# Layer 3 attention: the last image's softmax division and the last pair's gated output move to the vector engine, and the split of the negated maxima moves one unit earlier

A Trainium2 kernel in raw Bass, reviewed for correctness before it was run.

## The reference

~~~python
import numpy as np
import jax
import jax.numpy as jnp
def _softmax(x, axis=-1):
    return jax.nn.softmax(x, axis=axis)
def _gelu(x):
    return jax.nn.gelu(x, approximate=True)
def _silu(x):
    return jax.nn.silu(x)
def _sigmoid(x):
    return jax.nn.sigmoid(x)
def _layernorm(x, axis=-1, eps=1e-05):
    m = jnp.mean(x, axis=axis, keepdims=True)
    v = jnp.var(x, axis=axis, keepdims=True)
    return (x - m) / jnp.sqrt(v + eps)
def _scatter_add(tgt, idx, src, axis=0):
    return tgt.at[idx].add(src)
def _segment_sum(src, seg, n):
    return jax.ops.segment_sum(src, seg, n)
kernel_name = 'mk_conv_preact_d4_conv_nchw256_r4_baff97'
def setup_inputs(seed: int=0):
    np.random.seed(seed)
    _w = jnp.asarray
    def _rec_inputs():
        import jax
        import jax.numpy as jnp
        _gk = jax.random.key(seed)
        x = -0.0002023 + 1 * jax.random.normal(jax.random.fold_in(_gk, 1), (32, 64, 28, 28), jnp.float32)
        return x
    x = _rec_inputs()
    def _L0_conv_setup():
        import jax, jax.numpy as jnp
        import numpy as np
        from jax import lax
        B, CIN, H, W = (32, 64, 28, 28)
        COUT, KS, KEXP = (64, 3, 4)
        HIDDEN = int(CIN * 0.25)
        key = jax.random.key(seed)
        k1, k2, k3, k4 = jax.random.split(key, 4)
        x = jax.random.normal(k1, (B, CIN, H, W), dtype=jnp.float32)
        fc1_w = jax.random.normal(k2, (HIDDEN, CIN), dtype=jnp.float32) * np.float32(np.sqrt(2.0 / CIN))
        fc2_w = jax.random.normal(k3, (KEXP * COUT, HIDDEN), dtype=jnp.float32) * np.float32(np.sqrt(2.0 / HIDDEN))
        fc2_b = jnp.zeros((KEXP * COUT,), dtype=jnp.float32)
        he_std = np.float32(np.sqrt(2.0) * (CIN * KS * KS) ** (-0.5))
        weight = jax.random.normal(k4, (KEXP, COUT, CIN, KS, KS), dtype=jnp.float32) * he_std
        return {'x': x, 'fc1_w': fc1_w, 'fc2_w': fc2_w, 'fc2_b': fc2_b, 'weight': weight}
    _L0_conv_all = _L0_conv_setup()
    _L0_conv_in = {k: v for k, v in _L0_conv_all.items() if k in ('fc1_w', 'fc2_w', 'fc2_b', 'weight')}
    del _L0_conv_all
    def _L1_conv_setup():
        import jax, jax.numpy as jnp
        import numpy as np
        W_BIT = 2
        PS_BIT = 8
        IC = 64
        OC = 64
        K = 3
        N_XBAR = 144
        STRIDE = 1
        PAD = 1
        NUM_IC = min(IC, N_XBAR // (K * K))
        GROUPS = IC // NUM_IC
        QP_W = 2 ** W_BIT - 1
        QN_PS = -2 ** (PS_BIT - 1)
        QP_PS = 2 ** (PS_BIT - 1) - 1
        def lsq(v, s, qn, qp):
            vs = jnp.clip(v / s, qn, qp)
            vbar = vs + jax.lax.stop_gradient(jnp.round(vs) - vs)
            return vbar * s
        def conv2d(x, w):
            return jax.lax.conv_general_dilated(x, w, window_strides=(STRIDE, STRIDE), padding=((PAD, PAD), (PAD, PAD)), dimension_numbers=('NCHW', 'OIHW', 'NCHW'))
        key = jax.random.key(seed)
        k1, k2, k3, k4, k5 = jax.random.split(key, 5)
        x = jax.random.normal(k1, (16, IC, 56, 56), dtype=jnp.float32)
        weight = jax.random.normal(k2, (OC, IC, K, K), dtype=jnp.float32) * 0.05
        w_scale = jax.random.uniform(k3, (GROUPS,), dtype=jnp.float32) * 0.04 + 0.01
        ps_scale_p = jax.random.uniform(k4, (GROUPS,), dtype=jnp.float32) * 0.05 + 0.02
        ps_scale_n = jax.random.uniform(k5, (GROUPS,), dtype=jnp.float32) * 0.05 + 0.02
        return {'x': x, 'weight': weight, 'w_scale': w_scale, 'ps_scale_p': ps_scale_p, 'ps_scale_n': ps_scale_n}
    _L1_conv_all = _L1_conv_setup()
    _L1_conv_in = {k: v for k, v in _L1_conv_all.items() if k in ('weight', 'w_scale', 'ps_scale_p', 'ps_scale_n')}
    del _L1_conv_all
    def _L2_conv_setup():
        import jax, jax.numpy as jnp
        import numpy as np
        HEIGHT = 32
        WIDTH = 32
        def dct_filter(n: int) -> jnp.ndarray:
            v = jnp.arange(n, dtype=jnp.float32)[:, None]
            j = jnp.arange(n, dtype=jnp.float32)[None, :]
            f = jnp.cos(jnp.pi * (0.5 + j) * v / n) / jnp.sqrt(jnp.float32(n))
            scale = jnp.where(v != 0, jnp.sqrt(jnp.float32(2.0)), jnp.float32(1.0))
            return f * scale
        key = jax.random.key(seed)
        x = jax.random.normal(key, (16, 64, HEIGHT, WIDTH), dtype=jnp.float32)
        return {'x': x}
    _L2_conv_all = _L2_conv_setup()
    _L2_conv_in = {k: v for k, v in _L2_conv_all.items() if k in ()}
    del _L2_conv_all
    def _L3_conv_setup():
        import jax, jax.numpy as jnp
        import numpy as np
        N_GROUPS = 32
        N_HEADS = 4
        D_K = 16
        EPS = 1e-05
        key = jax.random.key(seed)
        ks = jax.random.split(key, 7)
        B, C, H, W = (16, 64, 32, 32)
        hd = N_HEADS * D_K
        x = jax.random.normal(ks[0], (B, C, H, W), dtype=jnp.float32)
        w_proj = jax.random.normal(ks[1], (3 * hd, C), dtype=jnp.float32) * (1.0 / np.sqrt(C))
        b_proj = jnp.zeros((3 * hd,), dtype=jnp.float32)
        gn_w = jnp.ones((C,), dtype=jnp.float32)
        gn_b = jnp.zeros((C,), dtype=jnp.float32)
        w_out = jax.random.normal(ks[2], (C, hd), dtype=jnp.float32) * (1.0 / np.sqrt(hd))
        b_out = jnp.zeros((C,), dtype=jnp.float32)
        return {'x': x, 'w_proj': w_proj, 'b_proj': b_proj, 'gn_w': gn_w, 'gn_b': gn_b, 'w_out': w_out, 'b_out': b_out}
    _L3_conv_all = _L3_conv_setup()
    _L3_conv_in = {k: v for k, v in _L3_conv_all.items() if k in ('w_proj', 'b_proj', 'gn_w', 'gn_b', 'w_out', 'b_out')}
    del _L3_conv_all
    return {'x': x, 'L0_conv_fc1_w': _L0_conv_in['fc1_w'], 'L0_conv_fc2_w': _L0_conv_in['fc2_w'], 'L0_conv_fc2_b': _L0_conv_in['fc2_b'], 'L0_conv_weight': _L0_conv_in['weight'], 'L1_conv_weight': _L1_conv_in['weight'], 'L1_conv_w_scale': _L1_conv_in['w_scale'], 'L1_conv_ps_scale_p': _L1_conv_in['ps_scale_p'], 'L1_conv_ps_scale_n': _L1_conv_in['ps_scale_n'], 'L3_conv_w_proj': _L3_conv_in['w_proj'], 'L3_conv_b_proj': _L3_conv_in['b_proj'], 'L3_conv_gn_w': _L3_conv_in['gn_w'], 'L3_conv_gn_b': _L3_conv_in['gn_b'], 'L3_conv_w_out': _L3_conv_in['w_out'], 'L3_conv_b_out': _L3_conv_in['b_out']}
def reference(x, L0_conv_fc1_w, L0_conv_fc2_w, L0_conv_fc2_b, L0_conv_weight, L1_conv_weight, L1_conv_w_scale, L1_conv_ps_scale_p, L1_conv_ps_scale_n, L3_conv_w_proj, L3_conv_b_proj, L3_conv_gn_w, L3_conv_gn_b, L3_conv_w_out, L3_conv_b_out):
    import jax
    import jax.numpy as jnp
    def _L0_conv_ref(x, fc1_w, fc2_w, fc2_b, weight):
        import jax, jax.numpy as jnp
        import numpy as np
        from jax import lax
        B, CIN, H, W = (32, 64, 28, 28)
        COUT, KS, KEXP = (64, 3, 4)
        HIDDEN = int(CIN * 0.25)
        pooled = jnp.mean(x, axis=(2, 3))
        h = jax.nn.relu(pooled @ fc1_w.T)
        y = (h @ fc2_w.T + fc2_b).reshape(B, KEXP, COUT)
        prob = jax.nn.softmax(y / jnp.sqrt(jnp.float32(HIDDEN)), axis=1)
        agg_w = jnp.einsum('bko,koihw->boihw', prob, weight)
        def conv1(xi, wi):
            return lax.conv_general_dilated(xi[None], wi, window_strides=(1, 1), padding=((1, 1), (1, 1)), dimension_numbers=('NCHW', 'OIHW', 'NCHW'))[0]
        out = jax.vmap(conv1)(x, agg_w)
        return out
    def _L1_conv_ref(x, weight, w_scale, ps_scale_p, ps_scale_n):
        import jax, jax.numpy as jnp
        import numpy as np
        W_BIT = 2
        PS_BIT = 8
        IC = 64
        OC = 64
        K = 3
        N_XBAR = 144
        STRIDE = 1
        PAD = 1
        NUM_IC = min(IC, N_XBAR // (K * K))
        GROUPS = IC // NUM_IC
        QP_W = 2 ** W_BIT - 1
        QN_PS = -2 ** (PS_BIT - 1)
        QP_PS = 2 ** (PS_BIT - 1) - 1
        def lsq(v, s, qn, qp):
            vs = jnp.clip(v / s, qn, qp)
            vbar = vs + jax.lax.stop_gradient(jnp.round(vs) - vs)
            return vbar * s
        def conv2d(x, w):
            return jax.lax.conv_general_dilated(x, w, window_strides=(STRIDE, STRIDE), padding=((PAD, PAD), (PAD, PAD)), dimension_numbers=('NCHW', 'OIHW', 'NCHW'))
        B, _, H, W = x.shape
        xg = x.reshape(B, GROUPS, NUM_IC, H, W)
        wg = weight.reshape(OC, GROUPS, NUM_IC, K, K)
        s_w = w_scale[:, None, None, None, None]
        wg_t = jnp.transpose(wg, (1, 0, 2, 3, 4))
        wq_p = lsq(jax.nn.relu(wg_t), s_w, 0, QP_W)
        wq_n = lsq(jax.nn.relu(-wg_t), s_w, 0, QP_W)
        xg_t = jnp.transpose(xg, (1, 0, 2, 3, 4))
        vconv = jax.vmap(conv2d, in_axes=(0, 0))
        psum_p = vconv(xg_t, wq_p)
        psum_n = vconv(xg_t, wq_n)
        s_p = ps_scale_p[:, None, None, None, None]
        s_n = ps_scale_n[:, None, None, None, None]
        out_p = jnp.sum(lsq(psum_p, s_p, QN_PS, QP_PS), axis=0)
        out_n = jnp.sum(lsq(psum_n, s_n, QN_PS, QP_PS), axis=0)
        return out_p - out_n
    def _L2_conv_ref(x):
        import jax, jax.numpy as jnp
        import numpy as np
        HEIGHT = 32
        WIDTH = 32
        def dct_filter(n: int) -> jnp.ndarray:
            v = jnp.arange(n, dtype=jnp.float32)[:, None]
            j = jnp.arange(n, dtype=jnp.float32)[None, :]
            f = jnp.cos(jnp.pi * (0.5 + j) * v / n) / jnp.sqrt(jnp.float32(n))
            scale = jnp.where(v != 0, jnp.sqrt(jnp.float32(2.0)), jnp.float32(1.0))
            return f * scale
        B, C, H, W = x.shape
        Wx = dct_filter(W)
        Wy = dct_filter(H)
        y = jnp.einsum('bchw,vw->bchv', x, Wx)
        out = jnp.einsum('bchv,kh->bckv', y, Wy)
        return out
    def _L3_conv_ref(x, w_proj, b_proj, gn_w, gn_b, w_out, b_out):
        import jax, jax.numpy as jnp
        import numpy as np
        N_GROUPS = 32
        N_HEADS = 4
        D_K = 16
        EPS = 1e-05
        B, C, H, W = x.shape
        xg = x.reshape(B, N_GROUPS, C // N_GROUPS, H, W)
        mean = jnp.mean(xg, axis=(2, 3, 4), keepdims=True)
        var = jnp.var(xg, axis=(2, 3, 4), keepdims=True)
        xn = ((xg - mean) * jax.lax.rsqrt(var + EPS)).reshape(B, C, H, W)
        xn = xn * gn_w[None, :, None, None] + gn_b[None, :, None, None]
        xs = xn.reshape(B, C, H * W).transpose(0, 2, 1)
        qkv = (xs @ w_proj.T + b_proj).reshape(B, H * W, N_HEADS, 3 * D_K)
        q, k, v = jnp.split(qkv, 3, axis=-1)
        attn = jnp.einsum('bihk,bjhk->bijh', q, k) * D_K ** 0.5
        attn = jax.nn.softmax(attn, axis=2)
        h = jnp.einsum('bjhk,bijh->bihk', v, attn)
        h = h.reshape(B, H * W, N_HEADS * D_K)
        h = h @ w_out.T + b_out
        h = h * jax.nn.sigmoid(h)
        h = h + xs
        return h.transpose(0, 2, 1).reshape(B, C, H, W)
    def _gn(v, G=32, eps=1e-05):
        B_, C_, H_, W_ = v.shape
        g = v.reshape(B_, G, C_ // G, H_, W_)
        m = jnp.mean(g, axis=(2, 3, 4), keepdims=True)
        s = jnp.var(g, axis=(2, 3, 4), keepdims=True)
        return ((g - m) / jnp.sqrt(s + eps)).reshape(v.shape)
    def _ln_c(v, eps=1e-06):
        m = jnp.mean(v, axis=1, keepdims=True)
        s = jnp.var(v, axis=1, keepdims=True)
        return (v - m) / jnp.sqrt(s + eps)
    def _ln_t(v, eps=1e-05):
        m = jnp.mean(v, axis=-1, keepdims=True)
        s = jnp.var(v, axis=-1, keepdims=True)
        return (v - m) / jnp.sqrt(s + eps)
    def _to_tokens(v):
        B_, C_, H_, W_ = v.shape
        return v.reshape(B_, C_, H_ * W_).transpose(0, 2, 1)
    def _from_tokens(t, like):
        B_, C_, H_, W_ = like.shape
        return t.transpose(0, 2, 1).reshape(B_, C_, H_, W_)
    x = x + _L0_conv_ref(_gn(x), L0_conv_fc1_w, L0_conv_fc2_w, L0_conv_fc2_b, L0_conv_weight)
    x = x + _L1_conv_ref(_gn(x), L1_conv_weight, L1_conv_w_scale, L1_conv_ps_scale_p, L1_conv_ps_scale_n)
    x = x + _L2_conv_ref(_gn(x))
    x = x + _L3_conv_ref(_gn(x), L3_conv_w_proj, L3_conv_b_proj, L3_conv_gn_w, L3_conv_gn_b, L3_conv_w_out, L3_conv_b_out)
    return x
_drawn_inputs = setup_inputs
def setup_inputs(seed=0):
    import zlib
    import numpy as np
    out = dict(_drawn_inputs(seed))
    spreads = {'L0_conv_fc2_b': (0.0, 0.1),
     'L3_conv_b_proj': (0.0, 0.1),
     'L3_conv_gn_w': (1.0, 0.2),
     'L3_conv_gn_b': (0.0, 0.1),
     'L3_conv_b_out': (0.0, 0.377)}
    factors = {'L0_conv_fc1_w': 3.248, 'L0_conv_fc2_w': 3.045}
    for name, (base, spread) in spreads.items():
        noise = np.random.default_rng([zlib.crc32(name.encode()), seed]).standard_normal(out[name].shape)
        drawn = base * np.exp(spread * noise) if base else spread * noise
        out[name] = jnp.asarray(drawn.astype(out[name].dtype))
    for name, factor in factors.items():
        out[name] = (out[name] * factor).astype(out[name].dtype)
    return out
~~~

## The kernel before

This version passed the check below.

Parts that the change does not touch are left out, as marked.

~~~python
from contextlib import ExitStack
import numpy as np
import concourse.bass as bass
from concourse import mybir
B, C, H, W = 32, 64, 28, 28
T = H * W
NP = B // 2
HC = H // 2
CH = HC * W
BANK = 512
HID, KEXP = 16, 4
NG, GC = 4, 16
HP, WP = H + 2, W + 2
FLAT = HP * WP - 2
NH, DK = 4, 16
TT = 4 * W
NT = T // TT
NU = NT * NH
NW = NU // 2
QT = T // 128
QREST = T - QT * 128
NM = NH * QT + 1
DEN_ROWS = 28
EPS = 1e-5
MAGIC = 1.5 * 2.0**23
QN, QP, QW = -128.0, 127.0, 3.0
F32, BF16, F16 = mybir.dt.float32, mybir.dt.bfloat16, mybir.dt.float16
ALU = mybir.AluOpType
ACT = mybir.ActivationFunctionType
AX = mybir.AxisListType
FIELDS = [
# ... lines 32 to 37 left out
AT = {}
# ... lines 39 to 42 left out
PARAMS = _at
# ... lines 44 to 46 left out
ROWS_HM, ROWS_L, ROWS_ALL = DK * 6, DK * 7, DK * 7 + 2
def build(nc, x_in, params, w0_in, w1_in, out):
    ctx = ExitStack()
    with ctx:
        def sb(name, shape, dt=F32):
            return ctx.enter_context(nc.sbuf_tensor(name, shape, dt))
        def sem(name):
            return ctx.enter_context(nc.semaphore(name))
# ... lines 55 to 74 left out
        ARENA = 134 * 1024 // 4
# ... lines 76 to 92 left out
        PAD = HP * WP + 4
# ... lines 94 to 115 left out
        ks = [part([128, NH, T], BF16) for _ in range(4)]
        vs = [part([TT, NT, NH, 2 * DK]) for _ in range(4)]
        behind_vs = cut[0]
        probs = [part([TT, NH, CH]) for _ in range(2)]
        xs = part([128, T])
        q32 = part([128, T])
        k32 = part([128, T])
# ... lines 123 to 128 left out
        negm = part([NM, 2, 128], BF16)
        heads = [part([128, T]) for _ in range(4)]
        den_packed = part([NH * DEN_ROWS, T // DEN_ROWS])
        den_row = part([NH, T])
        den = part([128, T])
        q_bias = part([128, 1])
        half_b_out = part([128, 1])
        proj = part([128, T])
        gate = part([128, T])
        cut[0] = behind_vs
        xn2 = [part([128, T]) for _ in range(2)]
# ... lines 140 to 142 left out
        ps = ctx.enter_context(nc.psum_tensor("ps", [128, 8, BANK], F32))
        def two(bank, cols=CH, rows=slice(0, 128)):
            return ps[rows, bank:bank + 2, 0:cols]
        def halves(a):
            return a.rearrange("p (c n) -> p c n", c=2)
        def xp(p):
            return x[:, bass.ds(p, 1), :].rearrange("p a t -> p (a t)")
        def col(a, p):
# ... lines 151 to 188 left out
        s_e2 = {k: sem(f"s_e2_{k}") for k in (0, 2)}
        s_v2 = {k: sem(f"s_v2_{k}") for k in (1, 3)}
        s_split0 = sem("s_split0")
        s_ones = sem("s_ones")
        s_xs = sem("s_xs")
        s_pool = sem("s_pool")
        s_stack = [sem(f"s_stack{n}") for n in range(2)]
        s_first_k = sem("s_first_k")
        s_mrow = sem("s_mrow")
        s_s = sem("s_s")
        s_taken = sem("s_taken")
        s_pv = sem("s_pv")
        s_acc = sem("s_acc")
        s_packed = sem("s_packed")
        s_recip = sem("s_recip")
        s_row = sem("s_row")
        s_den = sem("s_den")
        s_head = sem("s_head")
        s_m = sem("s_m")
        s_mf = sem("s_mf")
        s_mx = sem("s_mx")
        s_negm = sem("s_negm")
        s_gate = sem("s_gate")
        s_done = sem("s_done")
        s_passed = {e: sem(f"s_passed_{e}".replace(".", "_"))
                    for e in (nc.sync.engine, nc.gpsimd.engine, nc.vector.engine)}
        s_init = sem("s_init")
        block = ctx.enter_context(nc.Block())
        AHEAD = 10
        NO_MAX = 0, 4, 22
        assert NU - len(NO_MAX) == NM
        def nth_max(u):
            return sum(k not in NO_MAX for k in range(u))
        def has_qk(s):
            return s % 2 == 1 and (s + 3) // 2 < NP
        def has_v(s):
            return s % 2 == 0 and (s + 2) // 2 < NP
        def has_out(s):
            return s % 2 == 0 and s >= 2
        def has_max(s, u):
            return u not in NO_MAX and s + 1 + (nth_max(u) + AHEAD) // NM < B
        U_Q, U_K, U_V, U_OUT = 2, 4, 4, 22
        U_RECIP = 9, 18
        U_LAST = [nth_max(u + 1) for u in range(NU)].index(NM - AHEAD)
        U_MT = U_LAST + 1
        U_NEGM = U_MT + 2
        def ring(s):
            for u in range(NU):
                yield u
                if u == U_Q and has_qk(s):
                    yield "q"
                if u == U_K and has_qk(s):
                    yield "k"
                if u == U_V and has_v(s):
                    yield "v"
                if u == U_OUT and has_out(s):
                    yield "out"
                if u == U_MT and s + 1 < B:
                    yield "mt"
        FIRST = ["q", "k", "v", "q", "k", "mt"]
        def at_ring(s, what):
            return len(FIRST) + sum(len(list(ring(t))) for t in range(s)) + list(ring(s)).index(what)
        BANK_ACC, BANK_MAX, MAX_BANKS = 4, 5, 3
        def weighed(u):
            return (u - 3) // 2 if u % 2 else None
        U_ACC0 = 2 * (NT - 1) + 3
        def max_units(s, u=0):
            return NM + AHEAD + NM * s + nth_max(u)
        def n_qk(s):
            return 2 + sum(has_qk(t) for t in range(s))
        def n_v(s):
            return 1 + sum(has_v(t) for t in range(s))
        def n_out(s):
            return sum(has_out(t) for t in range(s))
        MROW_DMAS = 2 * (NH + 1)
        STACK_DMAS = 6 * NH
        def stacked(im, n):
            return 16 * (STACK_DMAS * n - (STACK_DMAS // 2 if im == 0 else 0))
        def n_pool(s):
            return 9 * n_qk(s) - 8 + 2 * n_out(s)
        STEP_LOOP = 4, B // 4 - 2, 4
        PAIR_LOOP = 4, NP // 2 - 3, 2
        def l3_steps(step, eng):
            for s in range(4):
                step(s, None)
            with eng.Fori(0, STEP_LOOP[1]) as i:
                for j in range(4):
                    step(4 + j, i)
            for s in range(B - 4, B):
                step(s, None)
        def pair_steps(step, eng):
# ... lines 280 to 293 left out
        def _(sp):
# ... lines 295 to 323 left out
            def stack(im, s, i, k_too=True):
                to = (s + 3) % 4
                for h in range(NH):
                    r = im * C + h * DK
                    qp, kp = q_parts[r:r + DK, :, :], k_parts[r:r + DK, :, :]
                    for part in range(2):
                        rows = slice(part * 3 * DK, (part + 1) * 3 * DK)
                        sp.dma_start(qs[to][rows, h, :],
                                     qp[:, part:part + 1, :].to_broadcast([DK, 3, T])).then_inc(s_stack[im], 16)
                        if k_too:
                            sp.dma_start(ks[to][rows, h, :], kp[:, :, :]).then_inc(s_stack[im], 16)
# ... lines 335 to 352 left out
            def l3_dma(s, i):
                if s + 1 < B:
                    minus_max((s + 1) % 4, s, i)
                if has_qk(s):
                    wait_apart(sp, s_pool, lin(lambda t: n_pool(t) + 9, s, i, 4))
                    if s >= 1:
                        wait_apart(sp, s_s, lin(lambda t: at_ring(t, 0), s, i, 4))
# ... lines 360 to 364 left out
                if s % 2 == 1 and s >= 3:
                    p = (s - 3) // 2
                    wait_apart(sp, s_done, lin(lambda t: (t - 1) // 2, s, i, 4))
                    pr = p if i is None else 2 * i + p
                    sp.dma_start(out_dram[:, bass.ds(pr, 1), :].rearrange("c n t -> c (n t)"),
                                 xp(pr)).then_inc(s_out, 16)
            l3_steps(l3_dma, sp)
            sp.wait_ge(s_done, NP)
            sp.dma_start(out_dram[:, NP - 1, :], x[:, NP - 1, :]).then_inc(s_out, 16)
            sp.wait_ge(s_out, 16 * NP)
        @block.gpsimd
        def _(pool):
# ... lines 377 to 386 left out
            for g in range(NG):
                for sign, n0 in ((1.0, 0), (-1.0, 64)):
                    a = w1_raw[:, g, :, n0:n0 + 64]
                    last = nc.gpsimd.tensor_scalar(a, a, sign, 0.0, ALU.mult, ALU.max)
                link(last)
                a = w1_raw[:, g, :, :]
                link(nc.gpsimd.tensor_scalar(a, a, inv_sw[0:W1_ROWS, g:g + 1], QW, ALU.mult, ALU.min))
                link(nc.gpsimd.tensor_scalar(w1[:, g, :, :], a, MAGIC, MAGIC, ALU.add, ALU.subtract))
            nc.gpsimd.memset(magic[:, :], MAGIC).then_inc(s_w1q, 1)
            def low(p, i):
# ... lines 397 to 427 left out
            def add_xs(p):
                nc.gpsimd.tensor_tensor(xp(p), xp(p), xs[:, :], ALU.add).then_inc(s_pool, 1)
            pool.wait_ge(s_xs, 1)
            add_xs(0)
            pool.wait_ge(s_split0, 1)
            for h in range(NH):
                kp = k_parts[h * DK:(h + 1) * DK, :, :]
                for part in range(2):
                    pool.dma_start(ks[0][part * 3 * DK:(part + 1) * 3 * DK, h, :], kp).then_inc(s_first_k, 16)
                pool.dma_start(ks[0][ROWS_HM:ROWS_L, h, :], kp[:, 0, :]).then_inc(s_first_k, 16)
            pool.wait_ge(s_xs, 2)
# ... lines 439 to 442 left out
            split(lambda k: 2 + k, lambda k: 4 + k, lambda im: stacked(im, 1))
            def spread(img, n):
                wait_apart(pool, s_acc, n)
                pool.dma_start(den_packed[:, :], heads[img % 4][DK:128:2 * DK, :]).then_inc(s_packed, 16)
            def gather(n):
                wait_apart(pool, s_recip, n)
                pool.dma_start(den_row[:, :], den_packed[:, :]).then_inc(s_row, 16)
            def fan_out(n16, before):
                wait_apart(pool, s_row, n16)
                if not isinstance(before, int) or before > 0:
                    wait_apart(pool, s_head, before)
                src = den_row[:, :]
                (row, _), (step, cols) = list(src.ap)
                pool.dma_start(den[:, :], bass.AP(src.tensor, src.offset, [[row, NH], [0, 2 * DK], [step, cols]])
                               ).then_inc(s_den, 16)
            def divide(img, n16):
                a = heads[img % 4][:, :]
                pool.wait_ge(s_den, n16)
                nc.gpsimd.tensor_tensor(a, a, den[:, :], ALU.mult).then_inc(s_head, 1)
            def l3_pool(s, i):
                num = lin(lambda t: t, s, i, 4)
                num16 = lin(lambda t: 16 * t, s, i, 4)
                between = [lambda: spread(s - 1, lin(lambda t: 2 * t, s, i, 4)), lambda: gather(num), lambda: fan_out(num16, lin(lambda t: t - 1, s, i, 4))]
                if s == 0:
                    between = [lambda: None] * 3
                if has_qk(s):
                    p = (s + 3) // 2
                    wait_apart(pool, s_xs, lin(lambda t: n_qk(t) + 1, s, i, 4))
                    add_xs(p if i is None else 2 * i + p)
                    pool.wait_ge(s_pool, lin(lambda t: n_pool(t) + 1, s, i, 4))
                    split(lambda k: lin(lambda t: n_pool(t) + 1 + k, s, i, 4),
                          lambda k: lin(lambda t: at_ring(t, "qk"[k]) + 1, s, i, 4),
                          lambda im: lin(lambda t: stacked(im, (t + 3) // 2), s, i, 4), between)
                else:
                    for f in between:
                        f()
                if s >= 1:
                    divide(s - 1, num16)
                if has_out(s):
                    out_step(lambda k: lin(lambda t: n_pool(t) + k, s, i, 4),
                             lin(lambda t: t // 2, s, i, 4),
                             s // 2 - 1 if i is None else 2 * i + s // 2 - 1)
            def out_step(n, k, p):
                wait_apart(pool, s_gate, k)
                nc.gpsimd.tensor_tensor(xp(p), xp(p), proj[:, :], ALU.add).then_inc(s_pool, 1)
                nc.gpsimd.tensor_tensor(gate[:, :], proj[:, :], gate[:, :], ALU.mult).then_inc(s_pool, 1)
                wait_apart(pool, s_pool, n(2))
                nc.gpsimd.tensor_tensor(xp(p), xp(p), gate[:, :], ALU.add).then_inc(s_done, 1)
            l3_steps(l3_pool, pool)
            spread(B - 1, 2 * B)
            gather(B)
            fan_out(16 * B, B - 1)
            divide(B - 1, 16 * B)
            out_step(lambda k: n_pool(B) + k, NP, NP - 1)
        @block.scalar
        def _(act):
            def roots(layer):
                act.wait_ge(s_var, layer + 1)
                nc.scalar.activation(root[:, :], tot[:, :], ACT.Sqrt).then_inc(s_root, 1)
            roots(0)
            act.wait_ge(s_l0v, 3)
            nc.scalar.activation(prob[:, :, :], logit[:, :, :], ACT.Exp).then_inc(s_l0s, 1)
            def l0(p, i):
                act.wait_ge(s_aggt, lin(lambda q: q + 1, p, i, 2))
                if p >= 2:
                    act.wait_ge(s_conv, lin(lambda q: 2 * (q - 1), p, i, 2))
                nc.scalar.activation(pair_w[p % 2].rearrange("p y n -> p (y n)"), ps[:, 0, 0:3 * 128], ACT.Copy)
                nc.scalar.activation(last_w[p % 2].rearrange("p y n -> p (y n)"), ps[0:C, 1, 0:3 * 128],
                                     ACT.Copy).then_inc(s_convw, 1)
            pair_steps(l0, act)
            roots(1)
            def l1(p, i):
                act.wait_ge(s_xn1, lin(lambda q: q + 1, p, i, 2))
                if p >= 2:
                    for n in range(2):
                        act.wait_ge(s_shift[n], lin(lambda q: 32 * NG * (q - 1), p, i, 2))
                nc.scalar.activation(
                    split1[p % 2][:, 0, :].rearrange("p (y x) -> p y x", y=HP)[:, 1:1 + H, 1:1 + W],
                    xn1[:, :].rearrange("p (y x) -> p y x", y=H), ACT.Copy).then_inc(s_hi, 1)
                if p >= 1:
                    quantise(p - 1, i)
            def quantise(p, i):
                for u in range(2 * NG):
                    act.wait_ge(s_psum1, lin(lambda q: 8 * q + u + 1, p, i, 2))
                    if 8 * p + u >= 4:
                        act.wait_ge(s_quant, lin(lambda q: 8 * q + u - 3, p, i, 2))
                    nc.scalar.activation(halves(rounded[u % 4]), two(2 * (u % 2)), ACT.Identity,
                                         bias=magic[:, 0:1], scale=ratio[:, u % NG:u % NG + 1]
                                         ).then_inc(s_round, 1)
            act.wait_ge(s_w1q, 1)
            pair_steps(l1, act)
            quantise(NP - 1, None)
            roots(2)
            def copy2(k, to, q, p, i):
                act.wait_ge(s_t2[k], lin(lambda r: r + q - p + 1, p, i, 2))
                for b, (t0, t1) in enumerate(((0, 4), (4, NT))):
                    nc.scalar.activation(
                        to[q % 2][:, t0:t1, :].rearrange("p t n -> p (t n)"),
                        ps[0:TT, 2 * k + b, 0:(t1 - t0) * 128], ACT.Copy).then_inc(s_e2[k], 1)
# ... lines 542 to 549 left out
            def take_q(n, place):
                act.wait_ge(s_s, n + 1)
                nc.scalar.activation(halves(q32), two(2 * place), ACT.Identity, bias=q_bias[:, 0:1],
                                     scale=DK**0.5).then_inc(s_taken, 1)
            def take_k(n, place):
                act.wait_ge(s_s, n + 1)
                nc.scalar.activation(halves(k32), two(2 * place), ACT.Identity, bias=P("bk"),
                                     scale=1.0).then_inc(s_taken, 1)
            def take_v(n, place, a, b):
                act.wait_ge(s_s, n + 1)
                for k, (t0, t1) in enumerate(((0, 4), (4, NT))):
                    src = ps[0:TT, 2 * place + k, 0:(t1 - t0) * 128].rearrange(
                        "p (t i h d) -> p i t h d", i=2, h=NH, d=DK)
                    for im, to in enumerate((a, b)):
                        last = nc.scalar.activation(to[:, t0:t1, :, 0:DK], src[:, im], ACT.Copy)
                last.then_inc(s_taken, 1)
            def take_mt(n, place, img):
# ... lines 567 to 571 left out
            def take_out(n, place):
                act.wait_ge(s_s, n + 1)
                nc.scalar.activation(halves(proj), two(2 * place), ACT.Identity, bias=half_b_out[:, 0:1],
                                     scale=0.5).then_inc(s_taken, 1)
                act.wait_ge(s_taken, n + 1)
                nc.scalar.activation(gate[:, :], proj[:, :], ACT.Tanh).then_inc(s_gate, 1)
            def take_heads(img, c, pv):
                act.wait_ge(s_pv, pv)
                nc.scalar.activation(heads[img % 4][:, c * CH:(c + 1) * CH], ps[:, BANK_ACC, 0:CH],
                                     ACT.Copy).then_inc(s_acc, 1)
            act.wait_ge(s_ones, 1)
            act.wait_ge(s_init, 2)
# ... lines 584 to 590 left out
            def l3(s, i):
                for what in ring(s):
                    n = lin(lambda t: at_ring(t, what), s, i, 4)
                    place = at_ring(s, what) % 2
                    if what == "q":
                        act.wait_ge(s_pool, lin(n_pool, s, i, 4))
                        take_q(n, place)
                    elif what == "k":
# ... lines 599 to 603 left out
                    elif what == "out":
                        if s > 2:
                            act.wait_ge(s_done, lin(lambda t: t // 2 - 1, s, i, 4))
                        take_out(n, place)
                    else:
# ... lines 609 to 612 left out
                        nc.scalar.activation(probs[w % 2][:, 2 * pair:2 * pair + 2, :],
                                             two(2 * place, rows=slice(0, TT)), ACT.Exp).then_inc(s_taken, 1)
                        if what == 1 and s >= 1:
                            take_heads(s - 1, 1, lin(lambda t: NW * t, s, i, 4))
# ... lines 617 to 619 left out
            take_heads(B - 1, 1, NW * B)
            act.wait_ge(s_done, NP - 1)
            n = at_ring(B - 1, NU - 1) + 1
            take_out(n, n % 2)
        @block.tensor
        def _(pe):
# ... lines 626 to 642 left out
            def l0_transpose(p, i):
# ... lines 644 to 646 left out
                for y in range(3):
                    n = slice(y * 128, (y + 1) * 128)
                    nc.tensor.transpose(ps[:, 0, n],
                                        agg[p % 2][:, 3 * y:3 * y + 2, :].rearrange("p t i -> p (t i)"), P("ident"))
                    last = nc.tensor.transpose(ps[0:C, 1, n], agg[p % 2][:, 3 * y + 2, :], P("ident"))
                last.then_inc(s_aggt, 1)
            def l0(p, i):
# ... lines 654 to 657 left out
                for c in range(2):
# ... lines 659 to 661 left out
                    for y in range(3):
                        for single in range(2):
                            for im in range(2):
                                rows = slice(0, C if single else 128)
                                w = (last_w if single else pair_w)[p % 2][:, y, im * C:(im + 1) * C]
                                at = (y + c * HC) * WP + 2 * single + im
                                rhs = pads[p % 2][im][rows, at:at + HC * WP].rearrange(
                                    "p (y x) -> p y x", x=WP)[:, :, 0:W]
                                last = nc.tensor.matmul(ps[im * C:(im + 1) * C, bank, 0:CH], w, rhs,
                                                        start=(y == 0 and not single), stop=(y == 2 and single == 1))
                    last.then_inc(s_conv, 1)
# ... lines 673 to 677 left out
            def l1_conv(p, i):
                for im in range(2):
                    pe.wait_ge(s_shift[im], lin(lambda q: 32 * NG * (q + 1), p, i, 2))
                    for g in range(NG):
# ... lines 682 to 684 left out
                        for c in range(2):
                            for y in range(3):
                                at = (y + c * HC) * WP
                                rhs = shifted[im][:, g, at:at + HC * WP].rearrange(
                                    "p (y x) -> p y x", x=WP)[:, :, 0:W]
                                last = nc.tensor.matmul(ps[:, 2 * (u % 2) + c, 0:CH], w1[:, g, y, :], rhs,
                                                        start=(y == 0), stop=(y == 2))
                        last.then_inc(s_psum1, 1)
            def l1_sum(p, i):
# ... lines 694 to 697 left out
                for c in range(2):
                    for n in range(3 * NG):
                        g, k = n // 3, n % 3
                        for im in range(2):
                            last = nc.tensor.matmul(
                                ps[im * C:(im + 1) * C, bank + c, 0:CH], sdiag[:, k, g, :],
                                quant[2 * (p % 2) + im][:, g, c * CH:(c + 1) * CH],
                                start=(n == 0), stop=(n == 3 * NG - 1))
# ... lines 706 to 840 left out
            def l3(s, i):
                def weigh_now(u):
# ... lines 843 to 845 left out
                    elif w is not None and w >= 0:
                        if w == 0 and s >= 1 or w == NT:
                            pe.wait_ge(s_acc, lin(lambda t: 2 * t + w // NT, s, i, 4))
                        weigh(s, w)
                def extra(what, halfway):
# ... lines 851 to 853 left out
                    if what == "out":
                        pe.wait_ge(s_head, lin(lambda t: t, s, i, 4))
                    if what == "mt":
                        pe.wait_ge(s_mx, lin(lambda t: t + 2, s, i, 4))
# ... lines 858 to 893 left out
            weigh(B - 1, NW - 1)
            pe.wait_ge(s_head, B)
            out_product(n % 2, B - 2)
        @block.vector
        def _(dve):
# ... lines 899 to 916 left out
            def group_stats(layer, mean, var, gm, gr, bank=7):
# ... lines 918 to 921 left out
                link(v.tensor_tensor(tot[:, :], dev[:, :], dev[:, :], ALU.mult))
                v.tensor_tensor(tot[:, :], tot[:, :], var, ALU.add).then_inc(s_stat, 1)
                dve.wait_ge(s_gmean, 2 * layer + 2)
                v.tensor_scalar(tot[:, :], ps[:, bank, NP:2 * NP], EPS, None, ALU.add).then_inc(s_var, 1)
                dve.wait_ge(s_root, layer + 1)
                link(v.reciprocal(tmp[:, :], root[:, :]))
# ... lines 928 to 949 left out
            link(v.reciprocal(ratio[:, :], P("l1_sps")))
            v.reciprocal(inv_sw[:, :], P("l1_sw")).then_inc(s_scales, 1)
            link(v.tensor_tensor(ratio[:, :], ratio[:, :], P("l1_sw"), ALU.mult))
            link(v.tensor_scalar(sps[:, :], P("l1_sps"), P("l1_sign"), None, ALU.mult))
# ... lines 954 to 970 left out
            group_stats(0, mv[:, :, 0], mv[:, :, 1], gmean, grstd)
            v.tensor_tensor(pooled[:, :], dev[:, :], grstd[:, :], ALU.mult).then_inc(s_l0v, 1)
            dve.wait_ge(s_l0t, 1)
            v.tensor_scalar(hid[:, :], ps[0:2 * HID, 6, 0:NP], 0.0, None, ALU.max).then_inc(s_l0v, 1)
            dve.wait_ge(s_l0t, 2)
            for k in range(KEXP):
                last = v.tensor_scalar(logit[:, :, k], ps[:, 5, k * NP:(k + 1) * NP], P("fc2_b")[:, k:k + 1],
                                       1.0 / HID**0.5, ALU.add, ALU.mult)
            link(last)
            link(v.tensor_reduce(lmax[:, :], logit[:, :, :], AX.X, ALU.max))
            v.tensor_tensor(logit[:, :, :], logit[:, :, :],
                            lmax[:, :].unsqueeze(2).to_broadcast([128, NP, KEXP]), ALU.subtract).then_inc(s_l0v, 1)
            dve.wait_ge(s_l0s, 1)
            link(v.tensor_reduce(lmax[:, :], prob[:, :, :], AX.X, ALU.add))
            link(v.reciprocal(lmax[:, :], lmax[:, :]))
            link(v.tensor_tensor(prob[:, :, :], prob[:, :, :],
                                 lmax[:, :].unsqueeze(2).to_broadcast([128, NP, KEXP]), ALU.mult))
            def mix(p, i):
                pr = at_pair(p, i)
# ... lines 990 to 992 left out
                if p >= 2:
                    dve.wait_ge(s_aggt, lin(lambda q: q - 1, p, i, 2))
                link(v.tensor_scalar(a, w0[:, 0, :], weight(0), None, ALU.mult))
                for k in range(1, KEXP):
                    last = v.scalar_tensor_tensor(a, w0[:, k, :], weight(k), a, ALU.mult, ALU.add)
                    if k < KEXP - 1:
                        link(last)
                last.then_inc(s_agg, 1)
            def pad(p, i):
# ... lines 1002 to 1004 left out
                for im in range(2):
                    r = slice(im * C, (im + 1) * C)
                    last = v.tensor_scalar(
                        pads[p % 2][im][r, 0:HP * WP].rearrange("p (y x) -> p y x", y=HP)[:, 1:1 + H, 1:1 + W],
                        xp(pr)[r, :].rearrange("p (y x) -> p y x", y=H), col(gmean, pr)[r, :],
                        col(grstd, pr)[r, :], ALU.subtract, ALU.mult)
                last.then_inc(s_pad, 1)
            mix(0, None)
# ... lines 1013 to 1015 left out
            def l0(p, i):
                for c in range(2):
                    dve.wait_ge(s_conv, lin(lambda q: 2 * q + c + 1, p, i, 2))
                    xc = halves(xp(at_pair(p, i)))[:, c, :]
                    last = v.tensor_tensor(xc, xc, ps[:, 3 + 2 * (p % 2) + c, 0:CH], ALU.add)
                    last.then_inc(s_added, 1)
                    if c == 0 and p + 2 < NP:
# ... lines 1023 to 1053 left out
            def add_sums(p, i):
                pr = at_pair(p, i)
                dve.wait_ge(s_sum, lin(lambda q: q + 1, p, i, 2))
                v.tensor_tensor(halves(xp(pr)), halves(xp(pr)), two(4 + 2 * (p % 2)), ALU.add).then_inc(s_sumx, 1)
                wait_apart(dve, s_sumx, lin(lambda q: q + 1, p, i, 2))
                stats(pr)
# ... lines 1060 to 1081 left out
            def add2(pr, q, p, i):
                dve.wait_ge(s_t2[3], lin(lambda r: r + q - p + 1, p, i, 2))
                for b, (t0, t1) in enumerate(((0, 4), (4, NT))):
                    xc = xp(pr).rearrange("p (k v) -> p v k", v=W)[:, 4 * t0:4 * t1, :]
                    v.tensor_tensor(xc, xc, ps[:, 6 + b, 0:(t1 - t0) * TT].rearrange("p (v k) -> p v k", k=H),
                                    ALU.add).then_inc(s_v2[3], 1)
                wait_apart(dve, s_v2[3], lin(lambda r: 2 * (r + q - p + 1), p, i, 2))
                stats(pr)
# ... lines 1090 to 1102 left out
            group_stats(3, mv[:, :, 0], mv[:, :, 1], gmean, grstd)
            link(v.tensor_tensor(mean1[:, :], dev[:, :], grstd[:, :], ALU.mult))
            link(v.tensor_tensor(rstd1[:, :], grstd[:, :], grstd[:, :], ALU.mult))
            link(v.tensor_tensor(rstd1[:, :], rstd1[:, :], mv[:, :, 1], ALU.mult))
            group_stats(4, mean1[:, :], rstd1[:, :], shift3, scale3)
            link(v.tensor_scalar(scale3[:, :], scale3[:, :], P("gn_w"), None, ALU.mult))
            link(v.tensor_tensor(shift3[:, :], shift3[:, :], scale3[:, :], ALU.mult))
            link(v.tensor_scalar(shift3[:, :], shift3[:, :], -1.0, P("gn_b"), ALU.mult, ALU.add))
            link(v.tensor_tensor(scale3[:, :], scale3[:, :], grstd[:, :], ALU.mult))
            link(v.tensor_tensor(tot[:, :], gmean[:, :], scale3[:, :], ALU.mult))
            link(v.tensor_tensor(shift3[:, :], shift3[:, :], tot[:, :], ALU.subtract))
            v.tensor_scalar(q_bias[:, :], P("bq"), DK**0.5, None, ALU.mult)
            dve.wait_ge(s_gmean, 11)
            v.tensor_scalar(half_b_out[:, :], ps[:, 6, 0:1], P("b_out"), 0.5, ALU.add, ALU.mult).then_inc(s_init, 1)
            dve.wait_ge(s_init, 2)
            def tokens(p):
                v.tensor_scalar(xs[:, :], xp(p), col(scale3, p), col(shift3, p), ALU.mult, ALU.add).then_inc(s_xs, 1)
            def take_max(img, v, j, m):
                for c in range(2):
                    dve.wait_ge(s_m, 2 * m + (c + 1))
                    scores = ps[:, BANK_MAX + (2 * j + c) % MAX_BANKS, 0:CH]
                    nc.vector.tensor_reduce(mx[img % 2][:, c, v:v + 1], scores, AX.X, ALU.max).then_inc(s_mf, 1)
            def join_max(img, m):
                wait_apart(dve, s_mf, 2 * m)
                v.tensor_tensor(mx_all[:, :], mx[img % 2][:, 0, :], mx[img % 2][:, 1, :], ALU.max).then_inc(s_mx, 1)
            def split_max(n):
                dve.wait_ge(s_taken, n)
                link(v.tensor_copy(negm[:, 0, :], neg32[:, :]))
                v.tensor_tensor(negm[:, 1, :], neg32[:, :], negm[:, 0, :], ALU.subtract).then_inc(s_negm, 1)
            def reciprocals(n16):
                dve.wait_ge(s_packed, n16)
                v.reciprocal(den_packed[:, :], den_packed[:, :]).then_inc(s_recip, 1)
            tokens(0)
            for k, (full, to) in enumerate(((q32, q_parts), (k32, k_parts))):
                dve.wait_ge(s_taken, k + 1)
                link(v.tensor_copy(to[:, 0, :], full[:, :]))
                link(v.tensor_tensor(full[:, :], full[:, :], to[:, 0, :], ALU.subtract))
                link(v.tensor_copy(to[:, 1, :], full[:, :]))
                last = v.tensor_tensor(to[:, 2, :], full[:, :], to[:, 1, :], ALU.subtract)
            last.then_inc(s_split0, 1)
            dve.wait_ge(s_pool, 1)
            dve.wait_ge(s_s, 3)
            tokens(1)
            for j in range(NM):
                take_max(0, j, j, j)
            join_max(0, NM)
            for j in range(AHEAD):
                take_max(1, j, j, NM + j)
                if j == 0:
                    split_max(6)
            def l3(s, i):
                for u in range(NU):
                    if u == 0 and has_qk(s):
                        dve.wait_ge(s_pool, lin(lambda t: n_pool(t), s, i, 4))
                        dve.wait_ge(s_s, lin(lambda t: at_ring(t - 1, "v") + 1, s, i, 4))
                        p = (s + 3) // 2
                        tokens(p if i is None else 2 * i + p)
                    if has_max(s, u):
                        j = nth_max(u) + AHEAD
                        take_max(s + 1 + j // NM, j % NM, nth_max(u), lin(lambda t: max_units(t, u), s, i, 4))
                    if u == U_LAST and s + 1 < B:
                        join_max(s + 1, lin(lambda t: max_units(t, u) + 1, s, i, 4))
                    if u == U_NEGM and s + 1 < B:
                        dve.wait_ge(s_mrow, lin(lambda t: MROW_DMAS * 16 * (t + 1), s, i, 4))
                        split_max(lin(lambda t: at_ring(t, "mt") + 1, s, i, 4))
                    if u == U_RECIP[s % 2] and s >= 1:
                        reciprocals(lin(lambda t: 16 * t, s, i, 4))
            for s in range(4):
                l3(s, None)
            looped(l3, STEP_LOOP, LINKS3)
            for s in range(B - 4, B):
                l3(s, None)
            reciprocals(16 * B)
LINKS3 = 4 * 1
def pack(a):
    f = np.float32
    par = np.zeros((128, PARAMS), f)
    def put(name, value, rows=slice(0, 128)):
        par[rows, AT[name][0]:AT[name][1]] = value
    def diag2(m):
        z = np.zeros((2 * m.shape[0], 2 * m.shape[1]), f)
        z[:m.shape[0], :m.shape[1]] = m
        z[m.shape[0]:, m.shape[1]:] = m
        return z
    put("ident", np.eye(128, dtype=f))
    put("pair_mean", np.kron(np.eye(64, dtype=f), np.full((2, 2), 0.5, f)))
    put("fold", np.tile(np.eye(64, dtype=f), (2, 1)))
    n = W
    j, k = np.arange(n, dtype=f)[None, :], np.arange(n, dtype=f)[:, None]
    d = np.cos(f(np.pi) * (f(0.5) + j) * k / f(n)) / np.sqrt(f(n))
    d = (d * np.where(k != 0, np.sqrt(f(2.0)), f(1.0))).astype(f)
    put("dct", np.kron(np.eye(4, dtype=f), d.T), slice(0, TT))
    put("fc1", diag2(a["L0_conv_fc1_w"].T))
    fc2 = a["L0_conv_fc2_w"].reshape(KEXP, C, HID)
    put("fc2", np.concatenate([diag2(fc2[k].T) for k in range(KEXP)], 1), slice(0, 2 * HID))
    put("fc2_b", np.tile(a["L0_conv_fc2_b"].reshape(KEXP, C).T, (2, 1)))
    put("l1_sw", np.broadcast_to(a["L1_conv_w_scale"], (128, NG)))
    put("l1_sps", a["L1_conv_ps_scale_p"], slice(0, 64))
    put("l1_sps", a["L1_conv_ps_scale_n"], slice(64, 128))
    put("l1_sign", 1.0, slice(0, 64))
    put("l1_sign", -1.0, slice(64, 128))
    w = a["L3_conv_w_proj"].reshape(NH, 3, DK, C)
    b = a["L3_conv_b_proj"].reshape(NH, 3, DK)
    for k, name in enumerate(("wq", "wk", "wv")):
        put(name, diag2(w[:, k].reshape(C, C).T))
    put("bq", np.tile(b[:, 0].reshape(C), 2)[:, None])
    put("bk", np.tile(b[:, 1].reshape(C), 2)[:, None])
    bv = np.zeros((NH, 2 * DK), f)
    bv[:, :DK] = b[:, 2]
    put("bv", bv.reshape(128, 1))
    put("gn_w", np.tile(a["L3_conv_gn_w"], 2)[:, None])
    put("gn_b", np.tile(a["L3_conv_gn_b"], 2)[:, None])
    wo = np.zeros((NH, 2 * DK, C), f)
    wo[:, :DK] = a["L3_conv_w_out"].T.reshape(NH, DK, C)
    put("w_out", wo.reshape(128, C))
    put("b_out", np.tile(a["L3_conv_b_out"], 2)[:, None])
    w0 = a["L0_conv_weight"].transpose(1, 0, 3, 4, 2).reshape(C, W0_COLS)
    w0 = np.ascontiguousarray(np.tile(w0, (2, 1)))
# ... lines 1221 to 1223 left out
def kernel(**inputs):
# ... lines 1225 to 1230 left out
    args = [nc.dram_tensor(n, v.shape, mybir.dt.from_np(v.dtype), kind="ExternalInput").ap()
            for n, v in arrays.items()]
    args.append(nc.dram_tensor("out", (B, C, H, W), F32, kind="ExternalOutput").ap())
# ... lines 1234 to 1237 left out
~~~

## The change

The last image has no later work to hide behind, so its chain of three DMAs, reciprocal, pool multiply and pool output step is exposed at the end of the kernel. The change does this tail on the vector engine. A shuffle inside each group of 32 partitions spreads the denominators over the head's rows, then each half is inverted and multiplied in place, and the gate and residual become two vector instructions. The split of the negated maxima also moves from two units after the maxima's transpose to one, so that the rows for the next image leave sooner.

~~~diff
--- before.py
+++ after.py
@@ -230,9 +230,9 @@
         U_Q, U_K, U_V, U_OUT = 2, 4, 4, 22
         U_RECIP = 9, 18
         U_LAST = [nth_max(u + 1) for u in range(NU)].index(NM - AHEAD)
         U_MT = U_LAST + 1
-        U_NEGM = U_MT + 2
+        U_NEGM = U_MT + 1
         def ring(s):
             for u in range(NU):
                 yield u
                 if u == U_Q and has_qk(s):
@@ -488,13 +488,8 @@
                 nc.gpsimd.tensor_tensor(gate[:, :], proj[:, :], gate[:, :], ALU.mult).then_inc(s_pool, 1)
                 wait_apart(pool, s_pool, n(2))
                 nc.gpsimd.tensor_tensor(xp(p), xp(p), gate[:, :], ALU.add).then_inc(s_done, 1)
             l3_steps(l3_pool, pool)
-            spread(B - 1, 2 * B)
-            gather(B)
-            fan_out(16 * B, B - 1)
-            divide(B - 1, 16 * B)
-            out_step(lambda k: n_pool(B) + k, NP, NP - 1)
         @block.scalar
         def _(act):
             def roots(layer):
                 act.wait_ge(s_var, layer + 1)
@@ -1171,9 +1166,19 @@
                 l3(s, None)
             looped(l3, STEP_LOOP, LINKS3)
             for s in range(B - 4, B):
                 l3(s, None)
-            reciprocals(16 * B)
+            for c in range(2):
+                dve.wait_ge(s_acc, 2 * B - 1 + c)
+                part_of = slice(c * CH, (c + 1) * CH)
+                a, sums = heads[(B - 1) % 4][:, part_of], xs[:, part_of]
+                link(v.stream_shuffle(sums, a, [DK + d % DK for d in range(2 * DK)]))
+                link(v.reciprocal(sums, sums))
+                last = v.tensor_tensor(a, a, sums, ALU.mult)
+            last.then_inc(s_head, 1)
+            dve.wait_ge(s_gate, NP)
+            link(v.scalar_tensor_tensor(gate[:, :], gate[:, :], 1.0, proj[:, :], ALU.add, ALU.mult))
+            v.tensor_tensor(xp(NP - 1), xp(NP - 1), gate[:, :], ALU.add).then_inc(s_done, 1)
 LINKS3 = 4 * 1
 def pack(a):
     f = np.float32
     par = np.zeros((128, PARAMS), f)
~~~

## The check

The check is the build for the chip, then a run in the instruction-level simulator with its race detector on. The run must end, and the outputs must be finite and agree with the reference within bounds. The ways it can end:

A. it passes
B. a data race: two accesses to the same memory (SBUF, PSUM or DRAM) that nothing orders, a PSUM bank conflict among them
C. a semaphore race: a wait that different increments can meet, or an increment or clear that is not ordered with a wait and can change what the wait sees
D. deadlock or hang: instructions wait on each other for ever, whether the build finds the cycle, the simulator stops, or the run times out
E. NaN or inf turns up in an output or on the way
F. wrong values: finite, but they differ from the reference by more than the check allows
G. a read of memory that was never written or still holds another tile's data, or an access out of bounds
H. the build refuses the kernel: no space, an operand or instruction that the hardware rules do not allow, or a check of the builder such as low-precision accumulation
I. the chip stops the program with an error

## The review, before the run

**Earlier split.** `NO_MAX = 0, 4, 22` and `NM - AHEAD` = 15 give `U_LAST` = 16 and `U_MT` = 17, so `U_NEGM` goes from 19 to 18. The waits in front of `split_max` (`s_mrow`, and `s_taken` at `at_ring(t, "mt") + 1`) do not depend on `U_NEGM`, so `neg32` and `negm` stay protected.

On odd steps `U_RECIP` is also 18, so the split now precedes `reciprocals`. A cycle would need "mt" to depend on this step's reciprocal.
- "mt" follows unit 17 in the ring and needs `join_max` from unit 16, already issued.
- ACT's `take_q` waits on pool only through `n_pool(s)`, which counts earlier pool steps.
- The `s_mrow` count covers row DMAs fed by the previous step's split.
- `take_max` of unit 18 comes first, so the three max banks do not hold PE before "mt".

No cycle was found.

**`heads[3]`.** ACT writes half c, then increments `s_acc`, two per image. Image 31 gives 63 and 64, which is exactly `2 * B - 1 + c`. While DVE works on half 0, ACT may write half 1; the columns are disjoint. PE reads after `pe.wait_ge(s_head, B)`. Pool's late `divide(30)` touches `heads[2]` and `den`, not `heads[3]` or `xs`.

**`xs` as scratch.** The last `tokens` is pair 15 at step 27. Its readers are pool's `add_xs(15)`, PE's q and k at step 27, and PE's v at step 28. PE's reads precede the `s_pv` that ACT waits for before half 0 of image 31, then ACT, then `s_acc` 63. Pool's read is followed by its own `s_pool` wait, the split, SP's stack DMAs and PE's use of them. Both chains reach DVE's first wait.

**`s_head`: least trusted.** Pool now gives 31 (images 0 to 30) and DVE gives 1. Nothing orders pool's `divide(30)` against DVE's increment, so either can be number 31.
- No wait asks for 31. PE's last wait asks for 32, which is the total, so both must have landed.
- PE's step-30 wait and pool's step-31 `fan_out` wait ask for 30. PE passes 30 before the weighing that leads to `s_acc` 64, so DVE's increment always follows pool's thirtieth.

The counts are unambiguous. Only a detector that rejects any two unordered increments would object.

**`s_done`.** Pool gives 15 and DVE the sixteenth. ACT's final `take_out` waits for 15 before `s_gate` reaches 16, and DVE waits for `s_gate` 16. SP's waits for 15 and 16 are met in order. The same chain keeps pool's last use of `proj` and `gate` ahead of ACT's rewrite and DVE's reads.

**Removed chain.** `spread`, `gather`, `fan_out`, `divide`, `out_step` and `reciprocals(16 * B)` leave together. No wait for image 31's `s_packed`, `s_recip`, `s_row` or `s_den` remains in the shown code.

**Same-engine hazards.** The Trainium skill's "VectorE: DVE Perf Modes" says a dependent vector instruction needs a semaphore. The shuffle, the reciprocal and the gate instruction are each wrapped in `link`. The unlinked multiply of half 0 shares no columns with half 1. The links lie outside the loop, so `LINKS3` still holds.

**Shuffle.** The mask has 32 entries, 16 to 31 twice, and stays inside each head's 32 rows. The Trainium skill's "GPSIMD Engine Reference" limits only routing across quadrants to 32 active partitions. This mask reads rows 17 to 31 of a head, where the old path read only row 16, so every column `DK:2*DK` of `vs` must be one. That fill is in omitted lines. The width of 2·DK suggests a full fill of ones, since PE reads all 32 columns.

**Arithmetic.** `(gate + 1) * proj` with `proj` = h/2 and `gate` = tanh(h/2) is h·sigmoid(h), as before. The operand order matches the `scalar_tensor_tensor` in `mix`. Denominator rows become about 1 and meet zero rows of `w_out`.

Chances: A 0.74, B 0.04, C 0.09, D 0.03, E 0.03, F 0.03, G 0.01, H 0.03, I 0.00

Forecast: A

## The result

The version passed the check.

## Which parts matter

Each of these was run through the same check:

- the change without its part at lines 234 to 234 (from `U_NEGM = U_MT + 2`) of the kernel before: passed the check
- the change without its part at lines 492 to 496 (from `spread(B - 1, 2 * B)`) of the kernel before: failed with a data race ("RaceCondition: Single-core race (core 0) / READ(arena) without proper synchronization with prior op WRITE(arena) which is DVE instruction #2596, but this READ is only synchronized with DVE instructions through #2593. The current op is SDMA packets on SWDGE queue 0 (qPoolDynamic) engines 4,5,6,7 (#105 on engine 0). / Prior Instruction I-12791 : DVE TensorTensor wait:S[s_dve]>=437 out=[dt.float32@arena_set+27485:[[34304, 128], [1, 392]]] in=[dt.float32@arena_set+27485:[[34304, 128], [1, 392]], dt.float32@arena_set+19264:[[34304, 128], [1, 392]]] op=AluOpTy")
- the change without its part at lines 1175 to 1175 (from `reciprocals(16 * B)`) of the kernel before: deadlocked ("DeadlockException: Deadlock detected! / simulate(): machine quiescent with 24 timeline(s) still parked — deadlock: /   core 0 I-12773: parked on SemWait { wait: SyncWait { sync_type: semaphore, id: 159, ant_name: Some("s_packed"), wait_mode: sem_ge_imm, wait_value: Some(512), wait_reg: None }, receive_overhead_ns: 7 }")

## Why

**Three hunks, two of them one unit.** The run with `U_NEGM = U_MT + 2` restored passed, so the earlier split stands apart from the new tail. The other two hunks must go together, as the two failed runs show.

**Pool's removed tail.** The run that kept pool's five lines beside the new vector code failed with a data race. The reported read is a set of SDMA packets on `qPoolDynamic`. The reported write is a DVE TensorTensor over 392 columns, in place, which is the shape of `v.tensor_tensor(a, a, sums, ALU.mult)` with `CH` = 392. This fits `spread(B - 1, 2 * B)` reading `heads[3]`. Its only wait there is `s_acc` at 64, which orders it after ACT and not after DVE's multiply. Deleting the chain removes that reader. Past the race, by the code as printed, pool would have stopped at `gather(B)`: it waits for `s_recip` 32, and DVE without `reciprocals(16 * B)` gives 31 (not run to that point).

**DVE's removed wait.** The run that left `reciprocals(16 * B)` in place of the new vector lines deadlocked on `s_packed` at 512. In code order the waiter is DVE, after its last `l3` step. The increment it needs would come from `spread(B - 1, ...)`, after pool's last step, and that line is gone. Steps 1 to 31 spread images 0 to 30, which gives 31 × 16 = 496. Nothing supplies the last 16.

**`heads[3]` in the new tail.** ACT writes half c and then increments `s_acc`, twice per image. `dve.wait_ge(s_acc, 2 * B - 1 + c)` is 63 and then 64, so each half is complete before DVE reads it. One lower would let the shuffle run beside ACT's copy (not run). PE reads after `pe.wait_ge(s_head, B)`.

**`s_head`.** Pool now gives 31 and DVE gives 1. Either may be the thirty-first, but the last wait asks for 32, the total. The waits for 30 are met by pool's increments alone, because PE's wait for 30 in step 30 comes before the weighing that leads to `s_acc` 64. The detector accepted two unordered increments here.

**`xs` as scratch.** Its last contents are pair 15, read by pool's `add_xs` and by PE's q, k and v in steps 27 and 28. Those readers lie upstream of `s_acc` 63, on which DVE waits before it first overwrites `xs`.

**`proj`, `gate` and the output.** Fifteen pool steps give `s_done` 15. ACT waits for `NP - 1` before it rewrites `proj` and `gate`, and DVE waits for `s_gate` 16. SP's last store waits for `s_done` 16.

**Numbers.** `[DK + d % DK for d in range(2 * DK)]` sends rows 16 to 31 of each head to both halves of its 32 rows. Every one of those rows must carry the denominator. The fill of `vs` is in omitted lines, but finite and matching outputs support it. `(gate + 1) * proj` equals the old sum of `proj` and `proj * gate`, apart from rounding.

**Not settled.** No timing is shown, so neither the shorter tail nor the earlier split is shown to be faster. The message points to half 0 without proving it: the write is #2596 and the read is synchronized through #2593, which fits the first shuffle, reciprocal and multiply coming right after the `reciprocals` of step 31.

## On a chip

The simulator pass does not show the shuffle, or the order between the linked vector instructions, on silicon. The Trainium skill's "DVE: scalar operands, raw-bit mode, write accounting and state across instructions" says that an instruction which writes more or fewer elements than its destination promises hangs the program; by the code the shuffle has equal shapes on both sides, but no chip run is shown.

## The review in hindsight

The forecast was right. The deciding steps were counting `s_acc` to 63 and 64, splitting `s_head` into 31 plus 1 and checking that no wait asks for 31, and noting that the old chain and `reciprocals(16 * B)` "leave together". The two failed runs confirm that last point from both sides.

The largest doubt, 0.09 on C for the two unordered increments of `s_head`, did not come true: every wait in the shown code is either at the total or at a count that pool alone has given before DVE can increment. The doubt about the ones in columns `DK:2*DK` of `vs` rested on omitted lines; the review inferred a full fill from PE reading all 32 columns, and the passing values agree. The cycle check on the earlier split was also right, though the run without that part shows it was independent of the rest. No real flaw stands out.

## What to carry to other kernels

When the last trip of a pipeline moves to another engine, remove the old producer and the old waiter in the same change. Here the producer left in place raced with the new in-place write, and the waiter left in place deadlocked 16 short of its count. Recount every semaphore whose increments now come from two engines, and check that each wait is either at the full total or at a count that the first engine alone has given before the second can increment.
